# A change to a kernel

A Trainium2 kernel in Tile for eight cores. Each change is traced through the code before it is run; then its result is given, and at the end why.

## The inputs

From the reference program:

~~~python
kernel_name = 'mk_seq_postln_d1_jaxref_r4_d4c86f'
_drawn_inputs = setup_float32
def setup_float32(seed: int=0):
    np.random.seed(seed)
    _w = jnp.asarray
    def _L0_attn_setup():
        import jax, jax.numpy as jnp
        import numpy as np
        B, T, D = (2, 512, 1024)
        H = 32
        HKV = 1
        HD = D // H
        key = jax.random.key(0)
        ks = jax.random.split(key, 9)
        s = lambda fan_in: 1.0 / np.sqrt(fan_in)
        return {'x': jax.random.normal(ks[0], (B, T, D), dtype=jnp.float32), 'wq_w': jax.random.normal(ks[1], (H * HD, D), dtype=jnp.float32) * s(D), 'wq_b': jax.random.normal(ks[2], (H * HD,), dtype=jnp.float32) * 0.02, 'wk_w': jax.random.normal(ks[3], (HKV * HD, D), dtype=jnp.float32) * s(D), 'wk_b': jax.random.normal(ks[4], (HKV * HD,), dtype=jnp.float32) * 0.02, 'wv_w': jax.random.normal(ks[5], (HKV * HD, D), dtype=jnp.float32) * s(D), 'wv_b': jax.random.normal(ks[6], (HKV * HD,), dtype=jnp.float32) * 0.02, 'wo_w': jax.random.normal(ks[7], (D, H * HD), dtype=jnp.float32) * s(H * HD), 'wo_b': jax.random.normal(ks[8], (D,), dtype=jnp.float32) * 0.02}
    _L0_attn_in = _L0_attn_setup()
    def _L0_ffn_setup():
        import jax, jax.numpy as jnp
        import numpy as np
        FP8_MAX = 448.0
        EPS = 1e-12
        key = jax.random.key(0)
        kx, kw = jax.random.split(key)
        x = jax.random.normal(kx, (8, 512, 1024), dtype=jnp.float32)
        weight = jax.random.normal(kw, (1024, 1024), dtype=jnp.float32) * 0.02
        return {'x': x, 'weight': weight}
    _L0_ffn_in = _L0_ffn_setup()
    _d = {'L0_attn_x': _L0_attn_in['x'], 'L0_attn_wq_w': _L0_attn_in['wq_w'], 'L0_attn_wq_b': _L0_attn_in['wq_b'], 'L0_attn_wk_w': _L0_attn_in['wk_w'], 'L0_attn_wk_b': _L0_attn_in['wk_b'], 'L0_attn_wv_w': _L0_attn_in['wv_w'], 'L0_attn_wv_b': _L0_attn_in['wv_b'], 'L0_attn_wo_w': _L0_attn_in['wo_w'], 'L0_attn_wo_b': _L0_attn_in['wo_b'], 'L0_ffn_weight': _L0_ffn_in['weight']}
    _x0 = _d['L0_attn_x']
    _d['L0_attn_x'] = jax.random.normal(jax.random.fold_in(jax.random.key(0), 1), (2, 2048, 1024), dtype=_x0.dtype)
    del _x0
    return _d
def setup_float32(seed=0):
    import zlib
    import numpy as np
    out = dict(_drawn_inputs(seed))
    spreads = {}
    factors = {'L0_attn_wq_b': 31.818, 'L0_attn_wk_b': 64.0, 'L0_attn_wo_b': 3.015}
    for name, (base, spread) in spreads.items():
        noise = np.random.default_rng([zlib.crc32(name.encode()), seed]).standard_normal(out[name].shape)
        drawn = base * np.exp(spread * noise) if base else spread * noise
        out[name] = jnp.asarray(drawn.astype(out[name].dtype))
    for name, factor in factors.items():
        out[name] = (out[name] * factor).astype(out[name].dtype)
    return out
def setup_inputs():
    return {k: jnp.asarray(v).astype(jnp.bfloat16) for k, v in setup_float32(0).items()}
~~~

## The kernel

This version passes the check below.

~~~python
from concourse import bass, mybir
from concourse.libnrt import PhysicalAddress, get_dma_mask_from_physical
from concourse.replica_groups import logical_to_physical_core_id
BF = mybir.dt.bfloat16
F32 = mybir.dt.float32
ACTF = mybir.ActivationFunctionType
ALU = mybir.AluOpType
ENG = mybir.EngineType
AX = mybir.AxisListType
D, H, HD, NT = 1024, 32, 32, 512
EPS = 1e-5
PE_NS = 1 / 1.95
TILES = [3, 1, 0, 2]
ALL8 = [list(range(8))]
def input_shard_spec():
    eight = ("core_a", "core_b", "hbm")
    return {"L0_attn_x": ("core_a", None, None),
            "L0_attn_wo_w": (None, eight)}
def kernel(tc, ins, outs):
    nc = tc.nc
    PSUM = bass.MemoryType.PSUM
    with tc.tile_pool(name="const", bufs=1) as cp, \
         tc.tile_pool(name="pt", bufs=5) as ptp, \
         tc.tile_pool(name="work", bufs=2) as wp, \
         tc.tile_pool(name="ps_s", bufs=2, space=PSUM) as ps_s, \
         tc.tile_pool(name="ps_a", bufs=1, space=PSUM) as ps_a, \
         tc.tile_pool(name="ps_m", bufs=1, space=PSUM) as ps_m, \
         tc.manual_schedule(engines={ENG.PE, ENG.Activation, ENG.DVE, ENG.Pool, ENG.SP}):
        body(tc, nc, ins, outs[0], cp, ptp, wp, ps_s, ps_a, ps_m)
def body(tc, nc, ins, out, cp, ptp, wp, ps_s, ps_a, ps_m):
    startup = tc.tile_pool(name="startup", bufs=1)
    sp = startup.__enter__()
    x = ins["L0_attn_x"]
    wq, bq = ins["L0_attn_wq_w"], ins["L0_attn_wq_b"]
    wk, bk = ins["L0_attn_wk_w"], ins["L0_attn_wk_b"]
    wv, bv = ins["L0_attn_wv_w"], ins["L0_attn_wv_b"]
    wo, bo = ins["L0_attn_wo_w"], ins["L0_attn_wo_b"]
    wf = ins["L0_ffn_weight"]
    def after(dma, dep, why):
        tc.add_manual_dep(dma.ins, dep.ins.name,
                          mybir.DependencyInfo(mybir.DependencyClass.Sync, mybir.DependencyReason.DATA), reason=why)
    pid_s = nc.sync.partition_id()
    c_s = nc.sync.snap(pid_s % 4)
    wkvn = sp.tile([64, D], BF, name="wkvn")
    nc.scalar.dma_start(out=wkvn[0:32, :], in_=wk[:, :])
    nc.scalar.dma_start(out=wkvn[32:64, :], in_=wv[:, :])
    xr = x[0].rearrange("(j c) d -> c j d", c=4)
    xnat = sp.tile([128, 4, D], BF, name="xnat")
    for a in range(4):
        nc.sync.dma_start(out=xnat[:, a, :],
                          in_=xr[bass.ds(c_s, 1), a * 128:(a + 1) * 128, :].rearrange("o j d -> (o j) d"))
    wqn = sp.tile([128, 3, D], BF, name="wqn")
    nc.sync.dma_start(out=wqn[:, 0:2, :], in_=wq[0:256, :].rearrange("(h p) d -> p h d", p=128))
    nc.sync.dma_start(out=wqn[:, 2, :], in_=wq[bass.ds(pid_s * 128, 128), :])
    bnat = sp.tile([32, 128], BF, name="bnat")
    ident = cp.tile([128, 128], BF, name="ident")
    ones = cp.tile([128, 512], BF, name="ones")
    nc.vector.memset(ones[:], 1.0)
    nc.vector.memset(ident[:], 1.0)
    nc.vector.memset(bnat[:], 0.0)
    row = lambda b: b[:].rearrange("(o p) -> o p", o=1)
    nc.scalar.dma_start(out=bnat[16:17, 0:32], in_=row(bk))
    nc.scalar.dma_start(out=bnat[16:17, 32:64], in_=row(bv))
    nc.scalar.dma_start(out=bnat[0:8, :], in_=bq[:].rearrange("(h p) -> h p", p=128))
    nc.scalar.dma_start(out=bnat[8:16, :], in_=bo[:].rearrange("(h p) -> h p", p=128))
    nc.scalar.preload_act_table_set("natural_log_exp_and_others")
    nc.gpsimd.affine_select(out=ident[:], in_=ident[:], pattern=[[-1, 128]], compare_op=ALU.is_equal,
                            fill=0.0, base=0, channel_multiplier=1)
    m4 = sp.tile([32, 4, 128], BF, name="m4")
    nc.vector.memset(m4[:], 1.0)
    nc.gpsimd.affine_select(out=m4[:].rearrange("j c (e i) -> j c e i", e=4),
                            in_=m4[:].rearrange("j c (e i) -> j c e i", e=4),
                            pattern=[[1, 4], [-1, 4], [-4, 32]], compare_op=ALU.is_ge,
                            fill=0.0, base=0, channel_multiplier=4)
    pd = [cp.tile([128, 4, 4, 4, 128], BF, name=f"pd{i}") for i in range(2)]
    def zero_pd(eng, i):
        for e in range(1, 4):
            eng.memset(pd[i][:, e, :, :, 0:32 * e], 0.0)
    zero_pd(nc.gpsimd, 0)
    pid_v = nc.vector.partition_id()
    c_v = nc.vector.snap(pid_v % 4)
    b_v = nc.vector.snap(pid_v // 4)
    msel = sp.tile([32, 128], BF, name="msel")
    nc.vector.tensor_copy(msel[:], m4[:, bass.ds(c_v, 1), :].rearrange("j o p -> j (o p)"))
    warm = ps_s.tile([128, 512], F32, name="warm", tag="s")
    def warmup(n):
        for i in range(n):
            nc.tensor.matmul(warm[:], ones[:, 0:128], ones[:], start=True, stop=True)
    warmup(8)
    wkvT = sp.tile([128, 8, 64], BF, name="wkvT")
    biasT = cp.tile([128, 32], F32, name="biasT")
    mask = cp.tile([128, 32], BF, name="mask")
    pt = ps_a.tile([128, 8, 64], BF, name="tpa", tag="a")
    for d in range(8):
        nc.tensor.transpose(pt[:, d, :], wkvn[:, d * 128:(d + 1) * 128], ident[0:64, 0:64])
    nc.vector.tensor_copy(wkvT[:], pt[:])
    warmup(4)
    xT = sp.tile([128, 8, NT], BF, name="xT")
    kvl = sp.tile([64, NT], BF, name="kvl")
    pkv = ps_m.tile([64, 512], F32, name="pkv", tag="m")
    tps = []
    def kv_mm(a):
        cs = slice(a * 128, (a + 1) * 128)
        for d in range(8):
            nc.tensor.matmul(pkv[:, cs], wkvT[:, d, :], xT[:, d, cs], start=(d == 0), stop=(d == 7))
    tp1 = ps_s.tile([128, 3, 8, 128], BF, name="tp", tag="s")
    tp2 = None
    for a in range(4):
        if a == 3:
            tp2 = ps_s.tile([128, 3, 8, 128], BF, name="tp2", tag="s")
        pt = tp1[:, a, :, :] if a < 3 else tp2[:, 0, :, :]
        for d in range(8):
            nc.tensor.transpose(pt[:, d, :], xnat[:, a, d * 128:(d + 1) * 128], ident[:])
        cs = slice(a * 128, (a + 1) * 128)
        nc.vector.tensor_copy(xT[:, 0:5, cs], pt[:, 0:5, :])
        nc.scalar.copy(xT[:, 5:8, cs], pt[:, 5:8, :])
        if a:
            kv_mm(a - 1)
        else:
            warmup(4)
        if a == 3:
            pt = ps_a.tile([128, 64], BF, name="tpb", tag="a")
            nc.tensor.transpose(pt[:, 0:32], bnat[:], ident[0:32, 0:32])
            nc.tensor.transpose(pt[:, 32:64], msel[:], ident[0:32, 0:32])
            nc.vector.tensor_copy(biasT[:], pt[:, 0:32])
            nc.vector.tensor_copy(mask[:], pt[:, 32:64])
    kv_mm(3)
    kv_evac = nc.vector.tensor_scalar(kvl[:], pkv[:], biasT[0:64, 16:17], None, op0=ALU.add)
    wqTl = sp.tile([128, 3, 8, 128], BF, name="wqTl")
    tq = [ps_a.tile([128, 8, 128], BF, name="tpq", tag="a")[:], tp2[:, 1, :, :], tp2[:, 2, :, :]]
    for k in (0, 2, 1):
        for d in range(8):
            nc.tensor.transpose(tq[k][:, d, :], wqn[:, k, d * 128:(d + 1) * 128], ident[:])
        (nc.scalar.copy if k == 1 else nc.vector.tensor_copy)(wqTl[:, k, :, :], tq[k])
    wqT = sp.tile([128, 8, 8, 128], BF, name="wqT")
    kva = sp.tile([64, 8, NT], BF, name="kva")
    with tc.collective(replica_groups=ALL8, shared_outs=[wqT[:], kva[:]], sems=2) as cc:
        s0, s1 = cc.sems
        i0 = cc.remote_dma_broadcast_einops(kva[:], kvl[:], remote_sem=s0, repeat="R p f -> S p R f")
        i1 = cc.remote_dma_broadcast_einops(wqT[:].rearrange("p r d h -> p r (d h)"),
                                            wqTl[:, 2, :, :].rearrange("p d h -> p (d h)"),
                                            remote_sem=s1, repeat="R p f -> S p R f")
        cc.wait_inc(s0, i0, acquire=[kva[:]])
        cc.wait_inc(s1, i1, acquire=[wqT[:]])
    qT = cp.tile([128, 8, NT], BF, name="qT")
    xbT = cp.tile([128, 8, NT], BF, name="xbT")
    kT = cp.tile([128, 16, 4, 32], BF, name="kT")
    vT = sp.tile([32, 16, 4, 32], BF, name="vT")
    vv = cp.tile([128, 16, 33], BF, name="vv")
    nc.vector.memset(vv[:, :, 32:33], 1.0)
    def pieces(mms, per, hold):
        out_, cur, cols, first = [], [], 0, True
        for i, (c, f) in enumerate(mms):
            cur.append(f)
            cols += c
            if cols >= per or i == len(mms) - 1:
                lastp = i == len(mms) - 1
                out_.append((cols * PE_NS, first, hold if lastp else 0, (lambda fs=cur: [f() for f in fs])))
                cur, cols, first = [], 0, False
        return out_
    def run(items):
        for it in items:
            it[3]()
    tail = [None]
    def mtile(shape, dtype, name):
        if tail[0] is None:
            return ps_m.tile(shape, dtype, name=name, tag="m")
        tail[0] += 1
        return (ps_m, ps_s, ps_s)[tail[0] % 3].tile(shape, dtype, name=name, tag="mss"[tail[0] % 3])
    def wq_l(h, d):
        return wqTl[:, h, d, :] if h < 2 else wqT[:, h, d, :]
    def qa_items(h0, nh, alt=False):
        st = {}
        cs = slice(TILES[0] * 128, TILES[0] * 128 + 128)
        def mm(k, d):
            if k == 0 and d == 0:
                st["pq"] = ps_a.tile([128, nh, 128], F32, name="pq", tag="a") if alt else mtile([128, nh, 128], F32, "pq")
            nc.tensor.matmul(st["pq"][:, k, :], wq_l(h0 + k, d), xT[:, d, cs], start=(d == 0), stop=(d == 7))
            if k == nh - 1 and d == 7:
                nc.vector.tensor_tensor(qT[:, h0:h0 + nh, cs], st["pq"][:],
                                        biasT[:, h0:h0 + nh].unsqueeze(2).to_broadcast([128, nh, 128]), op=ALU.add)
        return pieces([(128, lambda k=k, d=d: mm(k, d)) for k in range(nh) for d in range(8)], 512, 600)
    def qb_items(h):
        st = {}
        lo, hi = (0, 384) if TILES[0] == 3 else (128, 512)
        def mm(d):
            if d == 0:
                st["pq"] = mtile([128, 384], F32, "pq")
            nc.tensor.matmul(st["pq"][:], wq_l(h, d), xT[:, d, lo:hi], start=(d == 0), stop=(d == 7))
            if d == 7:
                nc.vector.tensor_scalar(qT[:, h, lo:hi], st["pq"][:], biasT[:, h:h + 1], None, op0=ALU.add)
        return pieces([(384, lambda d=d: mm(d)) for d in range(8)], 384, 600)
    woT = cp.tile([128, 8, D], BF, name="woT")
    def wo_items():
        st = {}
        def tr(d):
            if d == 0:
                st["p"] = mtile([128, 8, 128], BF, "tpo")
            nc.tensor.transpose(st["p"][:, d, :], won[:, d, :], ident[:])
            if d == 7:
                woS = sp.tile([128, D], BF, name="woS")
                woC = sp.tile([128, D], BF, name="woC")
                sm = sp.tile([128, 2], F32, name="wsum")
                nc.vector.tensor_copy(woS[:], st["p"][:].rearrange("p d h -> p (d h)"))
                nc.vector.reduce_sum(sm[:, 0:1], woS[:], axis=AX.X)
                nc.vector.tensor_scalar(sm[:, 1:2], sm[:, 0:1], 1.0 / D, None, op0=ALU.mult)
                nc.vector.tensor_scalar(woC[:], woS[:], sm[:, 1:2], None, op0=ALU.subtract)
                with tc.collective(replica_groups=ALL8, shared_outs=[woT[:]], sems=1) as cc:
                    (recv,) = cc.sems
                    inc = cc.remote_dma_broadcast_einops(woT[:], woC[:], remote_sem=recv, repeat="R p f -> S p R f")
                    cc.wait_inc(recv, inc, acquire=[woT[:]])
        return pieces([(128, lambda d=d: tr(d)) for d in range(8)], 512, 900)
    def xmean_pre(eng=None):
        for o in range(8):
            nc.gpsimd.tensor_scalar(xbT[:, o, :], xT[:, o, :], biasT[:, 8 + o:9 + o], None, op0=ALU.add)
        xs = sp.tile([128, NT], F32, name="xs")
        nc.gpsimd.tensor_tensor(xs[:], xbT[:, 0, :], xbT[:, 1, :], op=ALU.add)
        for o in range(2, 8):
            nc.gpsimd.tensor_tensor(xs[:], xs[:], xbT[:, o, :], op=ALU.add)
        xs16 = sp.tile([128, 2, NT], BF, name="xs16")
        nc.gpsimd.tensor_copy(xs16[:, 0, :], xs[:])
        nc.gpsimd.tensor_tensor(xs16[:, 1, :], xs[:], xs16[:, 0, :], op=ALU.subtract)
        return xs16
    def xmean_items():
        def f():
            p = mtile([128, 512], F32, "pk")
            for k in range(2):
                nc.tensor.matmul(p[:], ones[:, 0:128], xs16[:, k, :], start=(k == 0), stop=(k == 1))
            xm = sp.tile([128, NT], BF, name="xm")
            nc.vector.tensor_scalar(xm[:], p[:], 1.0 / D, None, op0=ALU.mult)
            for o in range(8):
                nc.gpsimd.tensor_tensor(xbT[:, o, :], xbT[:, o, :], xm[:], op=ALU.subtract)
        return [(525.0, True, 900, f)]
    delayed = []
    now = [0]
    def delay(n, f):
        delayed.append((now[0] + n, f))
    def post_items(t, A):
        last = t == TILES[-1]
        qs = slice(t * 128, (t + 1) * 128)
        st = {}
        hsplit = 6 if last else 8
        def tr(h):
            if h == 0:
                st["AT"] = wp.tile([128, 8, 128], BF, name="AT", tag="AT")
            if h in (0, hsplit):
                st["h0"] = h
                st["p"] = mtile([128, 8, 128], BF, "tpt")
            nc.tensor.transpose(st["p"][:, h - st["h0"], :], A[:, h * 128:(h + 1) * 128], ident[:])
            if h in (hsplit - 1, 7):
                nc.vector.tensor_copy(st["AT"][:, st["h0"]:h + 1, :], st["p"][:, 0:h + 1 - st["h0"], :])
        def wom(ob, k, h, h0, h1):
            o = ob * 4 + k
            if k == 0 and h == h0:
                st["p"] = mtile([128, 4, 128], F32, "pk")
                if ob == 0 and h1 == 8:
                    st["hT"] = wp.tile([128, 8, 128], BF, name="hT", tag="hT")
                    st["hs"] = wp.tile([128, 8, 128], BF, name="hs", tag="hs")
            nc.tensor.matmul(st["p"][:, k, :], woT[:, h, o * 128:(o + 1) * 128], st["AT"][:, h, :],
                             start=(h == h0), stop=(h == h1 - 1))
            if k == 3 and h == h1 - 1:
                os = slice(ob * 4, ob * 4 + 4)
                if h1 < 8:
                    if ob == 0:
                        st["hP"] = cp.tile([128, 8, 128], F32, name="hP")
                    nc.vector.tensor_tensor(st["hP"][:, os, :], st["p"][:], xbT[:, os, qs], op=ALU.add)
                    return
                hT, hs = st["hT"], st["hs"]
                nc.vector.tensor_tensor(hT[:, os, :], st["p"][:], st["hP"][:, os, :] if last else xbT[:, os, qs],
                                        op=ALU.add)
                if last:
                    nc.scalar.activation(hs[:, os, :], hT[:, os, :], ACTF.Square)
                else:
                    nc.gpsimd.tensor_tensor(hs[:, os, :], hT[:, os, :], hT[:, os, :], op=ALU.mult)
        def half(n, i):
            hT = st["hT"]
            if i == 0:
                st["p%d" % n] = mtile([128, 512], F32, "pk")
                if n == 0:
                    if not last:
                        st["u"] = wp.tile([128, D], F32, name="u", tag="u")
                    st["bs"] = wp.tile([128, 2, 6], F32, name="bs", tag="bs")
                    st["s"] = wp.tile([128, 8], F32, name="sm", tag="sm")
            p = st["p%d" % n]
            if i < 8:
                nc.tensor.matmul(p[:], hT[:, i, :], wfn[:, i, n * 512:(n + 1) * 512],
                                 start=(i == 0), stop=False, skip_group_check=True)
            else:
                d = i - 8
                nc.tensor.matmul(p[:, d * 128:(d + 1) * 128], hT[:, 4 * n + d, :], ident[:],
                                 start=False, stop=(d == 3), skip_group_check=True)
            if i == 11:
                if last:
                    nc.vector.bn_stats(st["bs"][:, n, :], p[:])
                else:
                    us = st["u"][:, n * 512:(n + 1) * 512]
                    nc.vector.tensor_copy(us, p[:])
                    nc.vector.bn_stats(st["bs"][:, n, :], us)
        def stats():
            ps = mtile([128, 1], F32, "pst")
            for d in range(8):
                nc.tensor.matmul(ps[:], st["hs"][:, d, :], ones[:, 0:1], start=(d == 0), stop=(d == 7))
            nc.vector.tensor_scalar(st["s"][:, 0:1], ps[:], 1.0 / D, EPS, op0=ALU.mult, op1=ALU.add)
        def fin():
            s = st["s"]
            mv = wp.tile([128, 2], F32, name="mv", tag="mv")
            nc.vector.bn_aggr(mv[:], st["bs"][:])
            nc.vector.scalar_tensor_tensor(s[:, 1:2], s[:, 0:1], EPS, mv[:, 1:2], op0=ALU.mult, op1=ALU.add)
            def act():
                nc.scalar.activation(s[:, 2:3], s[:, 1:2], ACTF.Ln)
                nc.scalar.activation(s[:, 3:4], s[:, 2:3], ACTF.Exp, scale=-0.5)
                y = wp.tile([128, D], BF, name="y", tag="y")
                if last:
                    nc.vector.scalar_tensor_tensor(s[:, 4:5], mv[:, 0:1], -1.0, s[:, 3:4], op0=ALU.mult, op1=ALU.mult)
                    nc.vector.tensor_scalar(y[:, 0:512], st["p0"][:], mv[:, 0:1], s[:, 3:4],
                                            op0=ALU.subtract, op1=ALU.mult)
                    nc.scalar.activation(y[:, 512:1024], st["p1"][:], ACTF.Identity, bias=s[:, 4:5], scale=s[:, 3:4])
                    send(y, t * 128, 2)
                else:
                    nc.vector.tensor_scalar(y[:], st["u"][:], mv[:, 0:1], s[:, 3:4], op0=ALU.subtract, op1=ALU.mult)
                    send(y, t * 128, 1)
            delay(0 if last else 2, act)
        trs = lambda h0, h1: pieces([(128, lambda h=h: tr(h)) for h in range(h0, h1)], 512, 600)
        wos = lambda ob, h0, h1: pieces([(128, lambda k=k, h=h: wom(ob, k, h, h0, h1)) for k in range(4)
                                         for h in range(h0, h1)], 512, 700)
        ffn = lambda n: pieces([(512 if i < 8 else 128, lambda i=i: half(n, i)) for i in range(12)], 512, 1300)
        if last:
            early = trs(0, 6) + wos(0, 0, 6) + wos(1, 0, 6)
            order = [(0, 0, 4), (1, 0, 4), (0, 4, 12), (1, 4, 12)]
            ff = [(0.0, False, 0, lambda n=n, a=a, b=b: [half(n, i) for i in range(a, b)]) for n, a, b in order]
            return early, trs(6, 8) + wos(0, 6, 8) + wos(1, 6, 8) + ff + [(0.0, False, 0, stats), (0.0, False, 0, fin)]
        return [], (trs(0, 8) + wos(0, 0, 8) + wos(1, 0, 8) + ffn(0) + [(8 * 25.0, True, 400, stats)] + ffn(1)
                    + [(0.0, False, 0, fin)])
    sender = {}
    def open_sends():
        late = sender["pool"] = tc.tile_pool(name="late", bufs=1)
        lp = late.__enter__()
        land = []
        for i, t in enumerate(TILES):
            if i < 2:
                land.append(nc.dram_tensor(f"land{i}", [8, 128, D], BF)[:].rearrange("r p d -> p r d"))
            else:
                land.append(lp.tile([128, 8, D], BF, name=f"ya{i}")[:])
        sender["land"] = land
        sender["cm"] = tc.collective(replica_groups=ALL8, shared_outs=land, sems=len(TILES) + 1)
        sender["cc"] = sender["cm"].__enter__()
        sender["n"] = 0
        sender["sem"] = 0
    def close_sends():
        sender["cm"].__exit__(None, None, None)
        sender["pool"].__exit__(None, None, None)
    def send(y, j0, parts):
        if not sender:
            startup.__exit__(None, None, None)
            open_sends()
        cc, i = sender["cc"], sender["n"]
        sender["n"] += 1
        w = D // parts
        land = [(sender["land"][i][:, :, k * w:(k + 1) * w], y[:, k * w:(k + 1) * w]) for k in range(parts)]
        sems = [cc.sems[sender["sem"] + k] for k in range(parts)]
        sender["sem"] += parts
        for arm in tc.SwitchCoreId([ENG.Pool]):
            rank = arm.logical % 8
            phys = [logical_to_physical_core_id(arm.logical - rank + r, arm.node_id_4, trn_type="TRN2")
                    for r in range(8)]
            masks = [get_dma_mask_from_physical(phys[r], phys[0]) for r in range(8)]
            if rank:
                to = PhysicalAddress.from_phys(phys[0], node_id=arm.node_id_4)
                for (ya, yy), recv in zip(land, sems):
                    cc.remote_dma(ya[:, rank, :], yy, remote_sem=recv, pid=to.pnc, routing_id=to.rid,
                                  dma_engine_mask=masks[rank])
            else:
                if i == 0:
                    cc.wait_entry_barrier(synchronizes=[land[0][0]])
                for (ya, _), recv in zip(land, sems):
                    cc.wait_inc(recv, sum(bin(m).count("1") for m in masks[1:]), acquire=[ya])
        with tc.If(pid_s == 0):
            o = [out[b].rearrange("(j c) d -> j c d", c=4)[j0:j0 + 128, :, :] for b in range(2)]
            for k, (ya, yy) in enumerate(land):
                nc.sync.dma_start(out=o[0][:, 0:1, k * w:(k + 1) * w], in_=yy.unsqueeze(1))
            for k, (ya, yy) in enumerate(land):
                nc.sync.dma_start(out=o[0][:, 1:4, k * w:(k + 1) * w], in_=ya[:, 1:4, :])
                nc.sync.dma_start(out=o[1][:, :, k * w:(k + 1) * w], in_=ya[:, 4:8, :])
    def spread(dst, p0, n0, n1):
        src = kva[p0:p0 + 32, bass.ds(b_v * 4, 4), n0 * 32:n1 * 32].rearrange("p e (n i) -> p n e i", i=32)
        return nc.vector.tensor_copy(dst[:, n0:n1, :, :], src)
    spreads = [spread(kT[32 * g:32 * g + 32], 0, 0, 2) for g in range(4)]
    first_spread = spreads[0]
    run(qa_items(0, 2))
    for g in range(4):
        spread(kT[32 * g:32 * g + 32], 0, 2, 16)
    spread(vT[:], 32, 0, 16)
    wfn = cp.tile([128, 8, D], BF, name="wfn")
    won = sp.tile([128, 8, 128], BF, name="won")
    dma = nc.sync.dma_start(out=won[:], in_=wo[:, :].rearrange("(k p) c -> p k c", p=128))
    after(dma, first_spread, "let the exchanges go first")
    for i in range(4):
        nc.sync.dma_start(out=wfn[:, 2 * i:2 * i + 2, :],
                          in_=wf[256 * i:256 * (i + 1), :].rearrange("(k p) n -> p k n", p=128))
    zero_pd(nc.gpsimd, 1)
    xs16 = xmean_pre()
    units = []
    avgroups = []
    def full_units(t, o):
        ids = []
        for m in range(2 * t):
            ids.append([])
            for g in range(4):
                ids[-1].append(len(units))
                units.append(dict(kind=("f",), t=t, g=g, w=512, hg=2 * o + 1,
                                  mm=[(2 * m + k, 2 * o, 2, t * 128, 128, k * 256) for k in range(2)]))
        return ids
    pdn = [0]
    def diag_units(t, pr):
        buf = pdn[0] % 2
        pdn[0] += 1
        ids = {}
        for e, parts in ((0, ((0, 0),)), (1, ((1, 0),)), (2, ((2, 0), (3, 256)))):
            for g in range(4):
                for ee, _ in parts:
                    ids.setdefault(ee, []).append(len(units))
                units.append(dict(kind=("d", e, buf, pr, t), t=t, g=g, w=[512, 384, 384][e], hg=4 * pr + 3,
                                  parts=parts,
                                  mm=[(4 * t + ee, 4 * pr, 4, t * 128 + 32 * ee, 128 - 32 * ee, off)
                                      for ee, off in parts]))
        return buf, ids
    for t in TILES:
        for pr in range(2):
            o = 2 * pr
            f0 = full_units(t, o)
            buf, dg = diag_units(t, pr)
            f1 = full_units(t, o + 1)
            for oo, fu in ((o, f0), (o + 1, f1)):
                seq = []
                df = [("d", e, buf, dg[e]) for e in range(4)]
                ff = [("f", m, fu[m]) for m in range(2 * t)]
                seq = ff + df if oo == o else df + ff
                for i, q in enumerate(seq):
                    avgroups.append(dict(t=t, o=oo, q=q, first=i == 0, last=i == len(seq) - 1,
                                         need=max(q[-1])))
    triples = [list(range(i, min(i + 3, len(units)))) for i in range(0, len(units), 3)]
    def emit_s(tr):
        s = ps_s.tile([128, 3, 512], F32, name="s", tag="s")
        for k in range(2):
            for si, ui in enumerate(tr):
                U = units[ui]
                if k < len(U["mm"]):
                    kb, h0, nh, q0, w, off = U["mm"][k]
                    g = U["g"]
                    nc.tensor.matmul(s[:, si, off:off + nh * w], kT[32 * g:32 * g + 32, kb, :, :].rearrange("p c i -> p (c i)"),
                                     qT[32 * g:32 * g + 32, h0:h0 + nh, q0:q0 + w], start=True, stop=True)
        return s
    SC = float(HD) ** -0.5
    masks = []
    def emit_exp(tr, s):
        p = None
        ns = 0.0
        i = 0
        while i < len(tr):
            U = units[tr[i]]
            j = i
            while j < len(tr) and units[tr[j]]["kind"] == U["kind"]:
                j += 1
            if U["kind"][0] == "f":
                if p is None:
                    p = ptp.tile([128, 3, 512], BF, name="p", tag="p")
                nc.scalar.activation(p[:, i:j, :], s[:, i:j, :], ACTF.Exp, scale=SC)
                for a in range(i, j):
                    units[tr[a]]["loc"] = (p, a)
                ns += (j - i) * 512 / 1.2 + 51
            else:
                buf = U["kind"][2]
                g0 = U["g"]
                for ee, off in U["parts"]:
                    w = 128 - 32 * ee
                    dst = pd[buf][:, ee, g0:g0 + j - i, :, :]
                    nc.scalar.activation(dst[:, :, :, 32 * ee:128],
                                         s[:, i:j, off:off + 4 * w].rearrange("p n (h q) -> p n h q", h=4),
                                         ACTF.Exp, scale=SC)
                    dm = dst[:, :, :, 32 * ee:32 * ee + 32].rearrange("p n h q -> p (n h) q")
                    masks.append((dm, 4 * (j - i)))
                    ns += (j - i) * 4 * w / 1.2 + 51
            i = j
        return ns
    avt = {}
    At = {}
    posts = {}
    def emit_av(G):
        t, o = G["t"], G["o"]
        if G["first"]:
            avt[0] = ps_a.tile([128, 8, 33], F32, name="av", tag="a")
            if o == 0:
                At[t] = wp.tile([128, D], BF, name="A", tag="A")
        a = avt[0]
        q = G["q"]
        lst = []
        if q[0] == "f":
            for k in range(2):
                for g in range(4):
                    p, sl = units[q[2][g]]["loc"]
                    for hl in range(2):
                        lst.append((hl * 4 + g, 2 * q[1] + k, p[:, sl, (k * 2 + hl) * 128:(k * 2 + hl) * 128 + 128]))
        else:
            e, buf = q[1], q[2]
            for g in range(4):
                for hl in range(2):
                    lst.append((hl * 4 + g, 4 * t + e, pd[buf][:, e, g, (o % 2) * 2 + hl, :]))
        for i, (h, kb, lhs) in enumerate(lst):
            nc.tensor.matmul(a[:, h, :], lhs, vv[:, kb, :], start=G["first"] and i == 0, stop=G["last"],
                             skip_group_check=True)
        if G["last"]:
            rc = wp.tile([128, 8], F32, name="rc", tag="rc")
            nc.vector.reciprocal(rc[:], a[:, :, 32])
            nc.vector.tensor_tensor(At[t][:, o * 256:(o + 1) * 256].rearrange("p (h e) -> p h e", e=32), a[:, :, 0:32],
                                    rc[:].unsqueeze(2).to_broadcast([128, 8, 32]), op=ALU.mult)
            if o == 2:
                posts[t] = post_items(t, At[t])
                fill.extend(posts[t][0])
            if o == 3:
                fill.extend(posts[t][1])
        return len(lst) * 25.0
    fill = []
    qdone = {TILES[0]: 1}
    def qmark(t, h):
        def f():
            qdone[t] = h
        return (0.0, False, 0, f)
    fill.extend(qa_items(2, 2) + [qmark(TILES[0], 3)] + qa_items(4, 4) + [qmark(TILES[0], 7)])
    fill.extend(wo_items())
    for h in range(8):
        fill.extend(qb_items(h) + [qmark(-1, h)])
        if h == 2:
            fill.extend(xmean_items())
    clk = dict(pe=0.0, dve=0.0, misc=0.0, av=0.0)
    def on_dve(ready, cost):
        clk["dve"] = max(clk["dve"], ready) + cost
        return clk["dve"]
    def do_fill(it):
        c, need, hold, f = it
        if need:
            clk["pe"] = max(clk["pe"], clk["misc"])
        f()
        clk["pe"] += c
        if hold:
            clk["misc"] = on_dve(clk["pe"] + 250, min(hold, 650)) + 100
            clk["dve"] += max(0, hold - 650)
    def need_q(tr):
        for u in tr:
            t, h = units[u]["t"], units[u]["hg"]
            while qdone.get(t if t == TILES[0] else -1, -1) < h:
                do_fill(fill.pop(0))
    N = len(triples)
    stiles = {0: emit_s(triples[0]), 1: emit_s(triples[1])}
    pv = ps_m.tile([128, 16, 32], BF, name="pv", tag="m")
    for n in range(16):
        nc.tensor.transpose(pv[:, n, :], vT[:, n, :, :].rearrange("p c i -> p (c i)"), ident[0:32, 0:32])
    nc.vector.tensor_copy(vv[:, :, 0:32], pv[:])
    act_end = 500.0
    sready = {0: 0.0, 1: 400.0}
    clk["pe"] = 1800.0
    avq = list(avgroups)
    tof = {}
    pready = {}
    def av_start(G):
        if any(u not in pready for u in G["q"][-1]):
            return None
        r = max(pready[u] for u in G["q"][-1])
        return max(r, clk["av"]) if G["first"] else r
    def do_av():
        G = avq.pop(0)
        clk["pe"] = max(clk["pe"], av_start(G))
        clk["pe"] += emit_av(G)
        if G["last"]:
            clk["av"] = on_dve(clk["pe"] + 250, 500) + 100
    for t in range(N):
        now[0] = t
        tr = triples[t]
        for u in tr:
            tof[u] = t
        if any(units[u]["kind"][0] == "f" for u in tr):
            while len({tof[u] for G in avq if G["q"][0] == "f" for u in G["q"][-1] if u in tof and tof[u] != t}) >= 5:
                do_av()
        act_end = max(act_end, sready[t] + 230) + emit_exp(tr, stiles.pop(t))
        for f in [f for k, f in delayed if k <= t]:
            f()
        delayed[:] = [(k, f) for k, f in delayed if k > t]
        limit = act_end + 750
        while True:
            G = avq[0] if avq else None
            st = av_start(G) if G else None
            late = st is not None and min(G["q"][-1]) <= (triples[t - 2][-1] if t >= 2 else -1)
            can_av = st is not None and st <= clk["pe"] + 60 and clk["pe"] + 400 <= limit
            can_fill = bool(fill) and not (fill[0][1] and clk["misc"] > clk["pe"] + 60) and clk["pe"] + fill[0][0] <= limit
            if can_av and (late or not can_fill):
                do_av()
            elif can_fill:
                do_fill(fill.pop(0))
            else:
                nxt = [v for v in (st, clk["misc"] if fill else None) if v is not None and clk["pe"] < v < act_end - 300]
                if not nxt:
                    break
                clk["pe"] = min(nxt)
        done = act_end + 200
        for dm, n in masks:
            nc.vector.tensor_tensor(dm, dm, mask[:].unsqueeze(1).to_broadcast([128, n, 32]), op=ALU.mult)
            done = on_dve(act_end + 150, 70 + n * 17) + 100
        masks.clear()
        for u in tr:
            pready[u] = done
        if t + 2 < N:
            need_q(triples[t + 2])
            clk["pe"] = max(clk["pe"], act_end + 150) + 108
            stiles[t + 2] = emit_s(triples[t + 2])
            clk["pe"] += 263
            sready[t + 2] = clk["pe"]
            clk["pe"] += 108
    while avq:
        emit_av(avq.pop(0))
    tail[0] = 0
    while fill or delayed:
        if fill:
            fill.pop(0)[3]()
        now[0] += 1
        for f in [f for k, f in delayed if k <= now[0]]:
            f()
        delayed[:] = [(k, f) for k, f in delayed if k > now[0]]
    close_sends()
~~~

## The check

Each version is built for the chip and then run in the instruction-level simulator with its race detector on. The run must end, and the outputs must be finite and agree with the reference within bounds. A version can fail by a data race, a semaphore race, a deadlock, NaN or inf, wrong values, a read of memory that it has not written, or a refusal by the build. The simulator fills memory that was never written with NaN and refuses most reads of bytes that still belong to an earlier tile. Tile gives a tile its slot at its first write; tiles of one tag take their slots in the order in which the code first writes them, while other ready work may be reordered; a deadlock over slots is found when the kernel is built.

## Change 1, to the kernel above

~~~diff
--- before.py
+++ after.py
@@ -12,6 +12,8 @@
 PE_NS = 1 / 1.95
 TILES = [3, 1, 0, 2]
 ALL8 = [list(range(8))]
+NEG = -1e30
+SAFE_SCORE = 0.0
 def input_shard_spec():
     eight = ("core_a", "core_b", "hbm")
     return {"L0_attn_x": ("core_a", None, None),
@@ -54,7 +56,12 @@
     nc.sync.dma_start(out=wqn[:, 2, :], in_=wq[bass.ds(pid_s * 128, 128), :])
     bnat = sp.tile([32, 128], BF, name="bnat")
     ident = cp.tile([128, 128], BF, name="ident")
-    ones = cp.tile([128, 512], BF, name="ones")
+    hsel = cp.tile([128, 4], BF, name="hsel")
+    nrm = cp.tile([128, 16], F32, name="nrm")
+    nc.vector.memset(hsel[:], 0.0)
+    for g in range(4):
+        nc.vector.memset(hsel[32 * g:32 * g + 32, g:g + 1], 1.0)
+    ones = cp.tile([128, 128], BF, name="ones")
     nc.vector.memset(ones[:], 1.0)
     nc.vector.memset(ident[:], 1.0)
     nc.vector.memset(bnat[:], 0.0)
@@ -85,7 +92,8 @@
     warm = ps_s.tile([128, 512], F32, name="warm", tag="s")
     def warmup(n):
         for i in range(n):
-            nc.tensor.matmul(warm[:], ones[:, 0:128], ones[:], start=True, stop=True)
+            for k in range(4):
+                nc.tensor.matmul(warm[:, k * 128:(k + 1) * 128], ones[:], ones[:], start=True, stop=True)
     warmup(8)
     wkvT = sp.tile([128, 8, 64], BF, name="wkvT")
     biasT = cp.tile([128, 32], F32, name="biasT")
@@ -247,6 +255,8 @@
                 st["h0"] = h
                 st["p"] = mtile([128, 8, 128], BF, "tpt")
             nc.tensor.transpose(st["p"][:, h - st["h0"], :], A[:, h * 128:(h + 1) * 128], ident[:])
+            if h == 7:
+                trdone.add(t)
             if h in (hsplit - 1, 7):
                 nc.vector.tensor_copy(st["AT"][:, st["h0"]:h + 1, :], st["p"][:, 0:h + 1 - st["h0"], :])
         def wom(ob, k, h, h0, h1):
@@ -262,7 +272,7 @@
                 os = slice(ob * 4, ob * 4 + 4)
                 if h1 < 8:
                     if ob == 0:
-                        st["hP"] = cp.tile([128, 8, 128], F32, name="hP")
+                        st["hP"] = sender["lp"].tile([128, 8, 128], F32, name="hP")
                     nc.vector.tensor_tensor(st["hP"][:, os, :], st["p"][:], xbT[:, os, qs], op=ALU.add)
                     return
                 hT, hs = st["hT"], st["hs"]
@@ -334,7 +344,7 @@
     sender = {}
     def open_sends():
         late = sender["pool"] = tc.tile_pool(name="late", bufs=1)
-        lp = late.__enter__()
+        lp = sender["lp"] = late.__enter__()
         land = []
         for i, t in enumerate(TILES):
             if i < 2:
@@ -485,11 +495,15 @@
     avt = {}
     At = {}
     posts = {}
+    trdone = set()
     def emit_av(G):
         t, o = G["t"], G["o"]
         if G["first"]:
             avt[0] = ps_a.tile([128, 8, 33], F32, name="av", tag="a")
             if o == 0:
+                k = TILES.index(t)
+                while k >= 2 and TILES[k - 2] not in trdone:
+                    do_fill(fill.pop(0))
                 At[t] = wp.tile([128, D], BF, name="A", tag="A")
         a = avt[0]
         q = G["q"]
@@ -509,29 +523,150 @@
             nc.tensor.matmul(a[:, h, :], lhs, vv[:, kb, :], start=G["first"] and i == 0, stop=G["last"],
                              skip_group_check=True)
         if G["last"]:
-            rc = wp.tile([128, 8], F32, name="rc", tag="rc")
-            nc.vector.reciprocal(rc[:], a[:, :, 32])
-            nc.vector.tensor_tensor(At[t][:, o * 256:(o + 1) * 256].rearrange("p (h e) -> p h e", e=32), a[:, :, 0:32],
-                                    rc[:].unsqueeze(2).to_broadcast([128, 8, 32]), op=ALU.mult)
+            evac_av(t, o, a)
+            last = t == TILES[-1]
             if o == 2:
                 posts[t] = post_items(t, At[t])
-                fill.extend(posts[t][0])
+                if last:
+                    guard(t, (0, 1, 2))
+                    fill.extend(posts[t][0])
             if o == 3:
+                guard(t, (3,) if last else (0, 1, 2, 3))
                 fill.extend(posts[t][1])
         return len(lst) * 25.0
+    def evac_av(t, o, a):
+        rc = wp.tile([128, 8], F32, name="rc", tag="rc")
+        nc.vector.reciprocal(rc[:], a[:, :, 32])
+        nc.vector.tensor_tensor(At[t][:, o * 256:(o + 1) * 256].rearrange("p (h e) -> p h e", e=32), a[:, :, 0:32],
+                                rc[:].unsqueeze(2).to_broadcast([128, 8, 32]), op=ALU.mult)
+    def norm_items(c, src, n):
+        st = {}
+        def sq():
+            st["s"] = wp.tile([128, 512], BF, name="sq", tag="sq")
+            nc.gpsimd.tensor_tensor(st["s"][:, 0:n], src, src, op=ALU.mult)
+        def mm():
+            p = mtile([128, n // 32], F32, "nps")
+            for i in range(n // 128):
+                nc.tensor.matmul(p[:, 4 * i:4 * i + 4], st["s"][:, i * 128:(i + 1) * 128], hsel[:],
+                                 start=True, stop=True)
+            nc.vector.reduce_max(nrm[:, c:c + 1], p[:], axis=AX.X)
+        return (0.0, False, 0, sq), (n // 128 * 25.0, True, 150, mm)
+    flags = {}
+    def flag_items(key, lo, hi):
+        def f():
+            r = wp.tile([128, 2], F32, name="nr", tag="nr")
+            rb = wp.tile([128, 2], BF, name="nrb", tag="nrb")
+            nc.vector.reduce_max(r[:, 0:1], nrm[:, 0:4], axis=AX.X)
+            nc.vector.reduce_max(r[:, 1:2], nrm[:, lo:hi], axis=AX.X)
+            nc.vector.tensor_scalar(rb[:], r[:], 1.03, None, op0=ALU.mult)
+            p = mtile([1, 2, 128], F32, "nps")
+            for i in range(2):
+                nc.tensor.matmul(p[:, i, :], rb[:, i:i + 1], ident[:], start=True, stop=True)
+            m = wp.tile([1, 4], F32, name="nm", tag="nm")
+            fl = cp.tile([1, 1], mybir.dt.int32, name="flag" + key)
+            nc.vector.reduce_max(m[:, 0:2], p[:], axis=AX.X)
+            nc.vector.tensor_tensor(m[:, 2:3], m[:, 0:1], m[:, 1:2], op=ALU.mult)
+            nc.vector.tensor_scalar(m[:, 3:4], m[:, 2:3], SAFE_SCORE * SAFE_SCORE * HD, None, op0=ALU.is_gt)
+            nc.vector.tensor_copy(fl[:], m[:, 3:4])
+            flags[key] = fl
+        return [(300.0, True, 500, f)]
+    regs = {}
+    def guard(t, octets):
+        key = "a" if t == TILES[0] else "b"
+        if key not in regs:
+            while key not in flags:
+                do_fill(fill.pop(0))
+            regs[key] = nc.values_load(flags[key][0:1, 0:1], engines=(ENG.PE, ENG.Activation, ENG.DVE),
+                                       min_val=0, max_val=1)
+        while clk["open"]:
+            do_fill(fill.pop(0))
+        with tc.If(regs[key] == 1):
+            exact(t, octets)
+    def exact(t, octets):
+        qs = slice(t * 128, (t + 1) * 128)
+        mn = wp.tile([128, 4, 128], BF, name="mn", tag="mn", bufs=1)
+        nc.vector.memset(mn[:], 0.0)
+        for e in range(4):
+            if e:
+                nc.vector.memset(mn[:, e, 0:32 * e], NEG)
+            nc.vector.tensor_scalar(mn[:, e, 32 * e:32 * e + 32], mask[:], -1.0, -NEG, op0=ALU.add, op1=ALU.mult)
+        mx = wp.tile([128, 4, 32], F32, name="mx", tag="mx", bufs=1)
+        nc.vector.memset(mx[:], 0.0)
+        for h in range(8 * octets[0], 8 * octets[-1] + 8):
+            g = slice(32 * (h % 4), 32 * (h % 4) + 32)
+            for ch in range(t + 1):
+                p = ps_m.tile([128, 4, 128], F32, name="xs", tag="m")
+                nc.tensor.matmul(p[:], qT[g, h // 4, qs], kT[g, 4 * ch:4 * ch + 4, :, :].rearrange("p n c i -> p n (c i)"),
+                                 start=True, stop=ch < t, skip_group_check=True)
+                if ch == t:
+                    for e in range(4):
+                        nc.tensor.matmul(p[:, e, :], mn[:, e, :], ident[:], start=False, stop=e == 3,
+                                         skip_group_check=True)
+                nc.vector.reduce_max(mx[:, ch, h:h + 1], p[:].rearrange("p e k -> p (e k)"), axis=AX.X)
+        for ch in range(1, t + 1):
+            nc.vector.tensor_tensor(mx[:, 0, :], mx[:, 0, :], mx[:, ch, :], op=ALU.max)
+        negm = wp.tile([128, 32], BF, name="negm", tag="negm", bufs=1)
+        mT = wp.tile([128, 128], BF, name="mT", tag="mT", bufs=1)
+        nc.vector.tensor_scalar(negm[:], mx[:, 0, :], -1.0, None, op0=ALU.mult)
+        nc.vector.memset(mT[:], 0.0)
+        p = ps_m.tile([32, 128], BF, name="xm", tag="m")
+        nc.tensor.transpose(p[:], negm[:], ident[:])
+        nc.vector.tensor_copy(mT[0:32, :], p[:])
+        for o in octets:
+            a = ps_a.tile([128, 8, 33], F32, name="xa", tag="a")
+            for m in range(2 * t + 2):
+                for g in range(4):
+                    p = ps_m.tile([128, 2, 2, 128], F32, name="xp", tag="m")
+                    for k in range(2):
+                        nc.tensor.matmul(p[:, k, :, :], kT[32 * g:32 * g + 32, 2 * m + k, :, :].rearrange("p c i -> p (c i)"),
+                                         qT[32 * g:32 * g + 32, 2 * o:2 * o + 2, qs], start=k == 0, stop=False,
+                                         skip_group_check=True)
+                    for k in range(2):
+                        for hl in range(2):
+                            h = (2 * o + hl) * 4 + g
+                            nc.tensor.matmul(p[:, k, hl, :], ident[:, h:h + 1].to_broadcast([128, 128]), mT[:],
+                                             start=False, stop=False, skip_group_check=True)
+                            e = 2 * m + k - 4 * t
+                            if e >= 0:
+                                nc.tensor.matmul(p[:, k, hl, :], ident[:], mn[:, e, :], start=False, stop=False,
+                                                 skip_group_check=True)
+                    px = wp.tile([128, 4, 128], BF, name="px", tag="px")
+                    nc.scalar.activation(px[:], p[:].rearrange("p k h q -> p (k h) q"), ACTF.Exp, scale=SC)
+                    for k in range(2):
+                        for hl in range(2):
+                            nc.tensor.matmul(a[:, hl * 4 + g, :], px[:, 2 * k + hl, :], vv[:, 2 * m + k, :],
+                                             start=m == 0 and g == 0 and k == 0 and hl == 0, stop=m == 2 * t + 1,
+                                             skip_group_check=True)
+            evac_av(t, o, a)
     fill = []
     qdone = {TILES[0]: 1}
     def qmark(t, h):
         def f():
             qdone[t] = h
         return (0.0, False, 0, f)
+    t0 = slice(TILES[0] * 128, TILES[0] * 128 + 128)
+    kn = [norm_items(c, kT[:, 4 * c:4 * c + 4, :, :].rearrange("p n c i -> p (n c i)"), 512) for c in range(4)]
+    qn = [norm_items(4 + c, qT[:, 4 * c:4 * c + 4, t0], 512) for c in range(2)]
+    lo = 0 if TILES[0] == 3 else 128
+    rn = [norm_items(6 + h, qT[:, h, lo:lo + 384], 384) for h in range(8)]
     fill.extend(qa_items(2, 2) + [qmark(TILES[0], 3)] + qa_items(4, 4) + [qmark(TILES[0], 7)])
+    fill.extend([kn[0][0], kn[1][0]])
     fill.extend(wo_items())
+    fill.extend([kn[0][1], kn[1][1], kn[2][0], kn[3][0]])
     for h in range(8):
         fill.extend(qb_items(h) + [qmark(-1, h)])
+        if h == 0:
+            fill.extend([kn[2][1], kn[3][1], qn[0][0], qn[1][0]])
+        if h == 1:
+            fill.extend([qn[0][1], qn[1][1]] + flag_items("a", 4, 6))
         if h == 2:
             fill.extend(xmean_items())
-    clk = dict(pe=0.0, dve=0.0, misc=0.0, av=0.0)
+        fill.append(rn[h][0])
+        if h:
+            fill.append(rn[h - 1][1])
+    fill.append(rn[7][1])
+    fill.extend(flag_items("b", 6, 14))
+    clk = dict(pe=0.0, dve=0.0, misc=0.0, av=0.0, open=0)
     def on_dve(ready, cost):
         clk["dve"] = max(clk["dve"], ready) + cost
         return clk["dve"]
@@ -539,7 +674,10 @@
         c, need, hold, f = it
         if need:
             clk["pe"] = max(clk["pe"], clk["misc"])
+            clk["open"] = 1
         f()
+        if hold:
+            clk["open"] = 0
         clk["pe"] += c
         if hold:
             clk["misc"] = on_dve(clk["pe"] + 250, min(hold, 650)) + 100
~~~

### Trace

1. The hunks, in order.
 - Constants `NEG = -1e30` and `SAFE_SCORE = 0.0`.
 - New `hsel` [128,4] BF and `nrm` [128,16] F32; `ones` shrinks from 512 to 128 columns.
 - `warmup` splits each matmul into four 128-column ones.
 - `tr` records `trdone`.
 - `hP` moves from `cp` to the `late` pool.
 - `emit_av` drains `fill` before it takes a third or fourth `A`; `evac_av` is factored out.
 - `norm_items`, `flag_items`, `guard` and `exact` are new. They use PSUM tags "m" and "a" and work tags sq, nr, nrb, nm, mn, mx, negm, mT and px.
 - `fill` gains the norm and flag items; `clk["open"]` follows open "m" groups.

2. Is the branch taken? The flag is `m[:, 2:3]` `is_gt` 0.0, a product of two maxima of squared norms. With random q and k it is positive, so the flag is 1 and `exact` runs for every tile. Its arithmetic therefore decides the output.

3. SBUF, in bytes per partition, sizes rounded up to 32.
 - cp: ident 256, ones 256, hsel 32, nrm 64, pd 32768, biasT 128, mask 64, qT 8192, xbT 8192, kT 4096, vv 1056, woT 16384, wfn 16384, flags 64. Sum 87936.
 - pt: 5 × 3072 = 15360.
 - work: old tags 14496 × 2 = 28992; new double-buffered tags (1024 + 96 + 1024) × 2 = 4288; mn, mx, negm and mT 1856. Sum 35136.
 - startup: wkvn 2048, xnat 8192, wqn 6144, bnat 256, m4 1024, msel 256, wkvT 1024, xT 8192, kvl 1024, wqTl 6144, wqT 16384, kva 8192, vT 4096, won 2048, woS 2048, woC 2048, wsum 32, xs 2048, xs16 2048, xm 1024. Sum 74272.
 - Total 212704. The Trainium skill's SBUF page gives about 208 KiB usable. It fits with about 100 to spare.
 - Late: two `ya` of 16384 plus hP 4096 = 36864, under the startup space it replaces.

4. PSUM: `ps_s` holds two 3-bank slots, `ps_a` and `ps_m` one bank each, 8 in all. `xs`, `xp` and `xa` are at most 2048 bytes. No bank is added.

5. Does any reader still need 512 columns of `ones`? The other uses are `ones[:, 0:128]` and `ones[:, 0:1]`. `warm` is never read, so its restarts lose nothing.

6. Is `sender["lp"]` set before `hP` is made? Tile 2 is last. Its o=0 waits for `trdone` of tile 1, and `fill` is FIFO, so tile 3's `fin` was popped before that. Its `act` is delayed two triples. Tile 2 has 88 units, about 29 triples, and the "f" groups may lag by only five, so `send` has run `open_sends` before tile 2's o=2 ends. Closed.

7. Slots of `sq` (2). kn0 and kn1 are squared, then multiplied, then kn2 and kn3 likewise. At h=0 qn0, qn1 and then rn0 are squared: rn0 needs qn0's slot, whose matmul is queued after `qb_items(1)`. Is that a cycle? Pool waits at rn0. PE reaches qn0's matmul through qb1, S and AV work that needs ACT and DVE, and no Pool instruction traced after rn0. `guard` "a" lies behind the flag item, which lies behind qn0's matmul. Pool is released. From rn1 on at most two are live.

8. Norm operands. `hsel` is zeroed, then set per quadrant. The matmul gives [128 rows, 4]; 16 columns for n=512 and 12 for 384. `nrm` columns 0:4, 4:6 and 6:14 are all written before the flag that reads them. The qn item writes `st["s"][:, 0:512]` from `qT[:, 4*c:4*c+4, t0]`, a [128,4,128] view. Element counts agree and neither operand is in PSUM, which Pool needs. Whether the builder wants equal ranks is not printed; this stays a risk.

9. `flag_items`: `rb[:, i:i+1]` against `ident` gives [1,128] at partition 0; the second start clears bits in the bank, not the first row's data, and nothing accumulates. The int32 flag is written by DVE before `values_load` reads it on PE, Activation and DVE. `exact` uses exactly those three engines.

10. `guard` and tag "m". Could a half-filled "m" tile block `xs`? `while clk["open"]` drains until a piece with a hold closes its group. The single-piece items carry both need and hold. The "a" slot is free because `evac_av` read `av` first; `ps_s`, where S tiles stay live, is not touched.

11. `exact`, maxima. t=3: h runs 0 to 31, ch 0 to 3; `qT[g, h//4, qs]` by four key blocks gives [128 q, 512 keys]. At ch=3 the `mn` matmuls add `mn[key, e, q]` transposed: NEG for q < 32e, (mask−1)·1e30 on the diagonal strip, 0 beyond. This matches `pd`'s zeros and `mask`. t=0 has one chunk and no max merge. For tile 2 at o=2 heads 24 to 31 stay at 0, unused.

12. `exact`, probabilities. k=0 starts and clears the bank; k=1 finds clear bits and overwrites, as the Trainium skill's PSUM page states for a matmul without `first_mm`. `ident[:, h:h+1]` broadcast as stationary gives out[key, q] = mT[h, q] = −max. `mT` is zeroed before rows 0:32 are copied, so no unwritten row enters. The mask index e = 2m+k−4t runs 0 to 3 at the end, in range. No matmul here has `stop=True`: `skip_group_check=True` is set, and the same page says `last_mm` has no observable effect.

13. Could row tiles collide in a bank? The two K=32 matmuls of one `xp` use one g. The next g takes the same bank only after the Exp has read it. The following matmuls use all 128 rows, so they share the row group and stay in queue order. Closed.

14. Accumulation: only the first of the octet's matmuls into `xa` starts; others overwrite clear columns, then add. Slot hl*4+g and `px[:, 2*k+hl, :]` match the normal order. The bf16 rounding of the max is common to numerator and denominator and cancels. Exp of about −1.8e29 goes to 0, and the true maximum keeps the sum near 1 or above. No inf arises.

15. `A`: the normal path writes it, `exact` rewrites it, and the transposes are queued only afterwards. For the last tile columns 0:768 are rewritten before `early` and 768:1024 before the rest. The added drain of `fill` ensures the old `A` has its readers traced before reuse.

16. Weighing. No certain fault was found. The riskiest new accesses are the PSUM sums in `xp`, closed by `start=k == 0` and the bit rule, and the rank mismatch in qn, which only builder strictness could turn into a refusal. SBUF fits by about 100 bytes. The forecast is a pass, with a build refusal the main alternative.

Verdict before the run: it passes the check (chance of passing: 69 in 100).

### Result

The version passed the check.

## Why change 1 passed

A near version deadlocked:

~~~text
concourse.bass_interp.DeadlockException: Deadlock detected!
Tile xs_1603 (needed by I-1591, BassTileConditionalBlock from kernel.py::575) is waiting for a slot of tag 'm' of pool 'ps_m' (bufs=1); all of that tag's slots are held by pq_1545.
If the tiles on a line above must be live at the same time, raise bufs= for their tag or give some of them another tag.
Core 0, ins I-3933, InstMatmult from kernel.py::197 deadlocked waiting for instruction I-1591, BassTileConditionalBlock from kernel.py::575 to start in instruction I-3933
Core 0, ins I-3934, InstMatmult from kernel.py::197 deadlocked waiting for instruction I-3933, InstMatmult from kernel.py::197 to start in instruction I-3934
[cut]
~~~

From that version to this one:

~~~diff
--- before.py
+++ after.py
@@ -256,4 +256,6 @@
                 st["p"] = mtile([128, 8, 128], BF, "tpt")
             nc.tensor.transpose(st["p"][:, h - st["h0"], :], A[:, h * 128:(h + 1) * 128], ident[:])
+            if h == 7:
+                trdone.add(t)
             if h in (hsplit - 1, 7):
                 nc.vector.tensor_copy(st["AT"][:, st["h0"]:h + 1, :], st["p"][:, 0:h + 1 - st["h0"], :])
@@ -494,4 +496,5 @@
     At = {}
     posts = {}
+    trdone = set()
     def emit_av(G):
         t, o = G["t"], G["o"]
@@ -499,4 +502,7 @@
             avt[0] = ps_a.tile([128, 8, 33], F32, name="av", tag="a")
             if o == 0:
+                k = TILES.index(t)
+                while k >= 2 and TILES[k - 2] not in trdone:
+                    do_fill(fill.pop(0))
                 At[t] = wp.tile([128, D], BF, name="A", tag="A")
         a = avt[0]
@@ -573,4 +579,6 @@
             regs[key] = nc.values_load(flags[key][0:1, 0:1], engines=(ENG.PE, ENG.Activation, ENG.DVE),
                                        min_val=0, max_val=1)
+        while clk["open"]:
+            do_fill(fill.pop(0))
         with tc.If(regs[key] == 1):
             exact(t, octets)
@@ -659,5 +667,5 @@
     fill.append(rn[7][1])
     fill.extend(flag_items("b", 6, 14))
-    clk = dict(pe=0.0, dve=0.0, misc=0.0, av=0.0)
+    clk = dict(pe=0.0, dve=0.0, misc=0.0, av=0.0, open=0)
     def on_dve(ready, cost):
         clk["dve"] = max(clk["dve"], ready) + cost
@@ -667,5 +675,8 @@
         if need:
             clk["pe"] = max(clk["pe"], clk["misc"])
+            clk["open"] = 1
         f()
+        if hold:
+            clk["open"] = 0
         clk["pe"] += c
         if hold:
~~~

The change could most easily have broken at the single-slot tag `m` of `ps_m`. `pieces` cuts a projection group into several `fill` items. The first piece opens the PSUM tile and only the last one queues the evacuation that frees it. `exact` allocates `xs`, `xm` and `xp` from the same one-slot tag, inside an If that is scheduled as one unit.

The near version lacked `while clk["open"]:` and could emit the If between two pieces. Its message shows this: `xs_1603` waits for tag `m`, held by `pq_1545`, while the matmuls I-3933 and then I-3934 wait behind conditional block I-1591. The block needs the slot, and the slot needs matmuls that come after the block. That those matmuls are the missing pieces of `pq_1545` is likely; the message does not pair them by name.

Here `do_fill` sets `clk["open"] = 1` when `need` is true and clears it when `hold` is nonzero. `guard` drains `fill` until the group is closed before it enters `tc.If`. The deciding rule comes from the message and the code: with `bufs=1`, no "m" group may straddle the block.

The `trdone` lines also differ, but this message concerns tag `m` only; no run of a version without just those lines is shown.

On a chip. No chip run of this version is shown, and a pass in the simulator leaves that open.

The trace in hindsight. The forecast was right. Step 10 decided it: it asks whether a half-filled "m" tile can block `xs` and closes this with the drain in `guard`.

One statement there is false: "The single-piece items carry both need and hold." The last tile's `(0.0, False, 0, stats)` carries neither, yet opens a PSUM tile through `mtile`, of tag `m` or, once `tail[0]` is set, of tag `m` or `s`; its `ff` pieces carry neither as well. They do no harm, because they enter `fill` only after the last `guard`.

The recounted numbers 212704 bytes and 88 units for tile 2 hold. The pass settles the doubts about the space and the operand ranks of the `qn` squares for this build. Step 16 ranked the `xp` sums above the slot of tag `m`, where the near version failed.

To carry over. When a conditional block that allocates from a one-slot tag is inserted into a hand-ordered stream, check that no tile of that tag has been opened whose remaining writes or evacuation are traced after the block.
